# A change to a kernel

A Trainium2 kernel in Tile for eight cores. Each change is traced through the code before it is run; then its result is given, and at the end why.

## The inputs

From the reference program:

~~~python
kernel_name = 'mk_sandwich_d1_jaxref_r8_be3f50'
~~~

The reference program's inputs, by name, type and shape, before any split over the cores:

~~~text
L0_attn_x: bfloat16 [8, 1024, 128]
L0_attn_Wq: bfloat16 [512, 128]
L0_attn_Wk: bfloat16 [512, 128]
L0_attn_Wv: bfloat16 [512, 128]
L0_attn_Wo: bfloat16 [128, 512]
L0_ffn_router_prob: bfloat16 [4, 256, 4]
L0_ffn_norm_w: bfloat16 [128]
L0_ffn_norm_b: bfloat16 [128]
L0_ffn_q_w: bfloat16 [128, 128]
L0_ffn_q_b: bfloat16 [128]
L0_ffn_k_w: bfloat16 [128, 128]
L0_ffn_k_b: bfloat16 [128]
L0_ffn_v_w: bfloat16 [128, 128]
L0_ffn_v_b: bfloat16 [128]
L0_ffn_o_w: bfloat16 [128, 128]
L0_ffn_o_b: bfloat16 [128]
~~~

## The kernel

This version passes the check below.

~~~python
import numpy as np
import ml_dtypes
from concourse import mybir
import concourse.bass as bass
F32 = mybir.dt.float32
BF = mybir.dt.bfloat16
ALU = mybir.AluOpType
ACTF = mybir.ActivationFunctionType
AX = mybir.AxisListType
EPS = 1e-5
SHIFT_SLACK = 60.0 * 128.0 ** 0.5
def input_shard_spec():
    return {"L0_attn_x": (("core_a", "core_b", "hbm"), None, None)}
C_IDENT, C_PERM, C_PLACE, C_HMASK, C_TRI, C_CENTER = 0, 128, 256, 512, 516, 644
C_END = C_CENTER + 512
def _consts():
    ident = np.eye(128, dtype=np.float32)
    perm = np.zeros((128, 128), np.float32)
    for j in range(128):
        perm[j ^ 8, j] = 1.0
    place = np.zeros((2, 128, 128), np.float32)
    for g in range(2):
        for h in range(4):
            for r in range(16):
                place[g, 64 * g + 16 * h + r, 32 * h + r] = 1.0
    hmask = np.zeros((128, 4), np.float32)
    for h in range(4):
        hmask[32 * h:32 * h + 32, h] = 1.0
    tri = np.zeros((128, 2, 64), np.float32)
    for a in range(2):
        for p in range(64):
            tri[: min(128, 2 * p + a + 1), a, p] = 1.0
    center = np.zeros((128, 4, 128), np.float32)
    for e in range(4):
        m = 128 >> e
        center[:m, e, :] = -1.0 / 128.0
        center[:m, e, :m] += np.eye(m)
    mats = np.concatenate([ident, perm, place[0], place[1], hmask, tri.reshape(128, 128),
                           center.reshape(128, 512)], axis=1)
    small = np.zeros((128, 8), np.float32)
    for e in range(4):
        small[: 128 >> e, e] = 1.0
    for h in range(4):
        small[32 * h + 16, 4] = 1.0
    small[:, 5] = -0.5
    d = np.arange(128) % 32
    inv = 1.0 / 10000.0 ** (2.0 * d / 64.0)
    ang = inv[:, None] * np.arange(1024)[None, :]
    sign = np.where((np.arange(128) % 64) < 32, -1.0, 1.0)[:, None]
    cos = np.cos(ang).reshape(128, 4, 1, 256)
    sin = (np.sin(ang) * sign).reshape(128, 4, 1, 256)
    rope = np.concatenate([cos, sin], axis=2)
    bf = ml_dtypes.bfloat16
    return mats.astype(bf), small.astype(np.float32), rope.astype(bf)
class _Buf:
    def __init__(self, kind, pool, bufs, shape, dt):
        self.kind, self.pool, self.bufs, self.shape, self.dt = kind, pool, bufs, shape, dt
        self.ops, self.tile = [], None
    def alloc(self):
        self.tile = self.pool.tile(self.shape, self.dt, name=self.kind, tag=self.kind, bufs=self.bufs)
    def __getitem__(self, k):
        return self.tile[k]
class _Op:
    def __init__(self, engs, fn, ready, anchor, name):
        self.engs, self.fn, self.ready, self.anchor, self.name = engs, fn, ready, anchor, name
        self.preds, self.succs, self.bufs = set(), set(), []
        self.end = self.eng = None
UNITS = [(c, p) for c in range(4) for p in range(4)]
ALL2 = [("2", e, g, [j]) for j in range(0, 8) for e, g in ((0, 0), (0, 1), (1, 0))]
ALL2 += [("2", 2, 0, [j, j + 1]) for j in (0, 2, 4, 6)]
ALL2 += [("2", 3, 0, [0, 1, 2, 3]), ("2", 3, 0, [4, 5, 6, 7])]
LAG, RESERVE, RATE, T0, DT = 6, 0, (0, 2, 2, 2), 9.0, 0.9
ROT = 1
LAT = {"P": 0.22, "A": 0.2, "V": 0.16, "G": 0.14, "D": 2.2}
BIAS = {"P": 0.0, "A": 0.0, "V": 0.5, "G": 0.0, "D": 0.0}
SELF = {"P": 0.0, "A": 0.06, "V": 0.07, "G": 0.07, "D": 0.0}
class _Graph:
    def __init__(self):
        self.ops, self.writer, self.readers = [], {}, {}
    def op(self, engs, fn, r=(), w=(), ready=0.0, anchor=None, name=""):
        o = _Op(engs, fn, ready, anchor, name)
        for k in list(r) + list(w):
            b = k[0] if isinstance(k, tuple) else k
            if isinstance(b, _Buf) and b not in o.bufs:
                o.bufs.append(b)
                b.ops.append(o)
        for k in r:
            if k in self.writer:
                o.preds.add(self.writer[k])
            self.readers.setdefault(k, set()).add(o)
        for k in w:
            if k in self.writer:
                o.preds.add(self.writer[k])
            o.preds |= self.readers.get(k, set())
            self.writer[k] = o
            self.readers[k] = set()
        o.preds.discard(o)
        for p in o.preds:
            p.succs.add(o)
        self.ops.append(o)
        return o
    def schedule(self, horizon):
        ops = self.ops
        for o in reversed(ops):
            c = min(o.engs.values())
            lst = (o.anchor if o.anchor is not None else horizon) - (0.0 if o.anchor is not None else c)
            for s in o.succs:
                lst = min(lst, s.lst - c - 0.2)
            o.lst = lst
        free = {"P": 0.0, "A": 0.0, "V": 0.0, "G": 0.0, "D": 0.0}
        allocs = {}
        todo = list(ops)
        order = []
        npred = {o: len(o.preds) for o in ops}
        avail = [o for o in ops if not npred[o]]
        ndone = 0
        while avail:
            best = {}
            for o in avail:
                slot = 0.0
                for b in o.bufs:
                    prev = allocs.setdefault(b.kind, [])
                    if b not in prev and len(prev) >= b.bufs:
                        slot = max([slot] + [99e9 if x.end is None else x.end + LAT[x.eng] for x in prev[-b.bufs].ops])
                if slot > 1e9:
                    continue
                opt = None
                for e, c in o.engs.items():
                    t = max(o.ready, slot, free[e])
                    for p in o.preds:
                        t = max(t, p.end + (SELF[e] if p.eng == e else LAT[p.eng]))
                    if opt is None or t + c + BIAS[e] < opt[0] + opt[2] + BIAS[opt[1]]:
                        opt = (t, e, c)
                best.setdefault(opt[1], []).append((opt[0], o.lst, opt[2], o))
            assert best, [o.name or hex(id(o)) for o in avail]
            pick = None
            for e, cand in best.items():
                t0 = min(x[0] for x in cand)
                x = min((x for x in cand if x[0] <= t0 + 0.1), key=lambda x: (x[1], x[0]))
                if pick is None or x[0] < pick[1][0]:
                    pick = (e, x)
            e, (t, _, c, o) = pick
            o.eng, o.start, o.end = e, t, t + c
            free[e] = o.end
            o.new = [b for b in o.bufs if b not in allocs[b.kind]]
            for b in o.new:
                allocs[b.kind].append(b)
            order.append(o)
            avail.remove(o)
            for s in o.succs:
                npred[s] -= 1
                if not npred[s]:
                    avail.append(s)
        assert len(order) == len(ops), [o.name for o in ops if o.end is None][:20]
        return order
def kernel(tc, ins, outs):
    nc = tc.nc
    out = outs[0]
    PS = bass.MemoryType.PSUM
    mats_np, small_np, rope_np = _consts()
    mats_d = nc.inline_tensor(mats_np, "k_mats")
    small_d = nc.inline_tensor(small_np, "k_small")
    rope_d = nc.inline_tensor(rope_np.reshape(128, 2048), "k_rope")
    with (
        tc.tile_pool(name="const", bufs=1) as cp,
        tc.tile_pool(name="work", bufs=2) as wp,
        tc.tile_pool(name="ps_s", bufs=2, space=PS) as ps_s,
        tc.tile_pool(name="ps_mm", bufs=2, space=PS) as ps_mm,
        tc.tile_pool(name="ps_a1", bufs=1, space=PS) as ps_a1,
        tc.tile_pool(name="ps_a2", bufs=1, space=PS) as ps_a2,
    ):
        every = [cp.tile([128, 8, 256], BF, name=f"every{e}") for e in range(4)]
        with (
            tc.collective(replica_groups=[list(range(8))], shared_outs=[t[:] for t in every], sems=4) as cc,
            tc.manual_schedule(engines={mybir.EngineType.PE, mybir.EngineType.Activation, mybir.EngineType.DVE,
                                        mybir.EngineType.Pool}),
        ):
            _program(tc, ins, out, (mats_d, small_d, rope_d), cp, wp, ps_s, ps_mm, ps_a1, ps_a2, every, cc)
def _program(tc, ins, out, consts, cp, wp, ps_s, ps_mm, ps_a1, ps_a2, every, cc):
    nc = tc.nc
    mats_d, small_d, rope_d = consts
    V, A, G, T, SP = nc.vector, nc.scalar, nc.gpsimd, nc.tensor, nc.sync
    ENG = {"A": A, "V": V, "G": G, "P": T, "D": SP}
    nosync = mybir.DependencyInfo(mybir.DependencyClass.NoSync, mybir.DependencyReason.DATA)
    graph = _Graph()
    op = graph.op
    def mm(shape, dt=F32):
        return _Buf("mm", ps_mm, 2, shape, dt)
    def wk(kind, shape, dt, bufs):
        return _Buf(kind, wp, bufs, shape, dt)
    def cA(n):
        return 0.05 + n * 0.000833
    def cV(n, rate=1, ptr=False):
        return (n / rate + (125 if ptr else 65)) / 960.0
    def cP(*ns):
        return sum(max(0.03, n / 2000.0) for n in ns)
    def copy(eng, o, i):
        if eng is A:
            A.copy(o, i)
        else:
            eng.tensor_copy(out=o, in_=i)
    def affine(eng, o, i, scale, bias):
        if eng is A:
            A.activation(o, i, ACTF.Identity, bias=bias, scale=1.0 if scale is None else scale)
        elif scale is None:
            eng.tensor_scalar(out=o, in0=i, scalar1=bias, scalar2=None, op0=ALU.add)
        else:
            eng.tensor_scalar(out=o, in0=i, scalar1=scale, scalar2=bias, op0=ALU.mult, op1=ALU.add)
    x_sb = cp.tile([128, 4, 2, 128], BF, name="x_sb")
    x_v = ins["L0_attn_x"][0].rearrange("(c p t) e -> c p (t e)", p=128, t=2)
    mats = cp.tile([128, C_END], BF, name="mats")
    w_nat = {n: cp.tile([128, 4, 128], BF, name="nat_" + n) for n in ("Wq", "Wk", "Wv")}
    def load_w(eng, n):
        eng.dma_start(out=w_nat[n][:].rearrange("p t e -> p (t e)"),
                      in_=ins["L0_attn_" + n][:, :].rearrange("(p t) e -> p (t e)", t=4))
    rope = cp.tile([128, 4, 2, 256], BF, name="rope")
    rope_dv = rope_d[:, :].rearrange("p (c k t) -> p c k t", c=4, k=2)
    wo_nat = cp.tile([128, 512], BF, name="nat_Wo")
    small = cp.tile([128, 8], F32, name="small")
    f_nat = cp.tile([128, 4, 128], BF, name="f_nat")
    cols = cp.tile([128, 5], BF, name="cols")
    SP.dma_start(out=x_sb[:, 0].rearrange("p t e -> p (t e)"), in_=x_v[0])
    A.dma_start(out=mats[:, 0:256], in_=mats_d[:, 0:256])
    G.dma_start(out=small[:], in_=small_d[:, :])
    load_w(SP, "Wq")
    load_w(A, "Wk")
    SP.dma_start(out=rope[:, 0:1], in_=rope_dv[:, 0:1])
    load_w(A, "Wv")
    SP.dma_start(out=mats[:, 256:C_END], in_=mats_d[:, 256:C_END])
    SP.dma_start(out=x_sb[:, 1].rearrange("p t e -> p (t e)"), in_=x_v[1])
    SP.dma_start(out=rope[:, 1:4], in_=rope_dv[:, 1:4])
    for c in range(2, 4):
        SP.dma_start(out=x_sb[:, c].rearrange("p t e -> p (t e)"), in_=x_v[c])
    SP.dma_start(out=wo_nat[:], in_=ins["L0_attn_Wo"][:, :])
    for i, n in enumerate(("q", "k", "v", "o")):
        SP.dma_start(out=f_nat[:, i, :], in_=ins[f"L0_ffn_{n}_w"][:, :])
    with nc.allow_non_contiguous_dma(reason="tiny bias vectors"):
        for i, n in enumerate(("norm_w", "norm_b", "q_b", "v_b", "o_b")):
            SP.dma_start(out=cols[:, i:i + 1], in_=ins["L0_ffn_" + n][:].unsqueeze(1))
    R_X = [2.5, 5.5, 7.5, 8.0]
    R_ID, R_W, R_ROPE, R_LATE = 3.0, {"Wq": 3.3, "Wk": 3.7, "Wv": 4.5}, [4.0, 7.0, 7.0, 7.0], 12.0
    ident = mats[:, C_IDENT:C_IDENT + 128]
    perm = mats[:, C_PERM:C_PERM + 128]
    place = [mats[:, C_PLACE:C_PLACE + 128], mats[:, C_PLACE + 128:C_PLACE + 256]]
    hmask = mats[:, C_HMASK:C_HMASK + 4]
    tri = mats[:, C_TRI:C_TRI + 128]
    center = mats[:, C_CENTER:C_CENTER + 512]
    expo = small[:, 5:6]
    NQ = 6
    qbd = [cp.tile([128, 2, 256], BF, name=f"qbd{k}") for k in range(NQ)]
    zeros = cp.tile([128, 512], BF, name="zeros")
    vaug = cp.tile([128, 8, 8, 65], BF, name="vaug")
    v2aug = cp.tile([128, 8, 8, 17], BF, name="v2aug")
    kT = [cp.tile([128, 1024], BF, name=f"kT{p}") for p in range(4)]
    k2T = cp.tile([128, 2, 1024], BF, name="k2T")
    negA = [cp.tile([128, 2, 128], BF, name=f"negA{i}") for i in range(2)]
    attn2 = [cp.tile([128, 2, 128], BF, name=f"attn2_{e}") for e in range(4)]
    recs = cp.tile([128, 64 + 30], F32, name="recs")
    ptl = [cp.tile([128, 2, 512], BF, name=f"ptl{i}") for i in range(3)]
    acc2 = ps_a2.tile([128, 30, 17], F32, name="acc2")
    warm = cp.tile([128, 8], F32, name="warm")
    def zero(t, pat):
        return lambda e: e.memset(t[:].rearrange(pat).bitcast(F32), 0.0)
    qix = {(c, p): (4 * p + c) % NQ for c in range(4) for p in range(4)}
    op({"V": 0.3}, zero(zeros, "p t -> p t"), w=["zeros"])
    for i in range(NQ):
        op({"V": 0.3, "G": 0.25}, zero(qbd[i], "p b t -> p (b t)"), w=[("q", i), ("qh", i)])
    op({"A": 1.4}, lambda e: A.activation(warm[:], zeros[:, 0:8], ACTF.Exp), r=["zeros"])
    op({"G": 0.3}, lambda e: G.memset(vaug[:, :, :, 64:65], 1.0), w=[("v", j) for j in range(8)])
    for i in range(3):
        op({"G": 0.3}, lambda e, i=i: G.memset(ptl[i][:, 1].rearrange("p (b t) -> p b t", b=4)[:, :, 0:64], 0.0),
           w=[("ptl", i)])
    op({"G": 0.3}, lambda e: G.memset(v2aug[:, :, :, 16:17], 1.0), w=[("v2", j) for j in range(8)])
    for i in range(2):
        op({"G": 0.14}, zero(negA[i], "p a t -> p (a t)"), w=[("negA", i)])
    for e_ in range(1, 4):
        op({"G": 0.14}, zero(attn2[e_], "p a t -> p (a t)"), w=[("attn2", e_)])
    op({"P": 0.45}, lambda e: T.matmul(acc2[:].rearrange("p a d -> p (a d)"), lhsT=zeros[:, 0:128], rhs=zeros[:, 0:510],
                                       start=True, stop=False, skip_group_check=True), r=["zeros"], w=["acc2"])
    def stats(src_key, src_fn, tag, centered=False):
        st, mv = wk("st" + tag, [128, 2, 6], F32, 2), wk("mv" + tag, [128, 2, 2], F32, 4)
        for a in range(2):
            op({"V": cV(128)}, lambda e, a=a: V.bn_stats(out=st[:, a, :], in_=src_fn(a)), r=[src_key], w=[st] if a == 0 else [(st, 1)])
        for a in range(2):
            op({"V": 0.075}, lambda e, a=a: V.bn_aggr(out=mv[:, a, :], in_=st[:, a, :]),
               r=[st, (st, 1)], w=[mv] if a == 0 else [(mv, 1)])
        return mv
    def rsqrt(src, tag, s1, s2, bufs=4):
        va, r = wk("va" + tag, [128, 2], F32, 2), wk("r" + tag, [128, 2], F32, bufs)
        if s2 is None:
            op({"V": 0.07}, lambda e: V.tensor_scalar(out=va[:], in0=src[:, :, 1], scalar1=s1, scalar2=None, op0=ALU.add),
               r=[src, (src, 1)], w=[va])
        else:
            op({"V": 0.07}, lambda e: V.tensor_scalar(out=va[:], in0=src[:, :, 1], scalar1=s1, scalar2=s2,
                                                      op0=ALU.mult, op1=ALU.add), r=[src, (src, 1)], w=[va])
        op({"G": 0.66}, lambda e: G.tensor_tensor(out=r[:], in0=va[:], in1=expo.to_broadcast([128, 2]), op=ALU.pow),
           r=[va], w=[r], ready=3.5)
        return r
    xnT = [cp.tile([128, 256], BF, name=f"xnT{c}") for c in range(4)]
    wT = {}
    def ln(c):
        xc = x_sb[:, c]
        op({"D": 0.0}, lambda e: None, w=[("x", c)], ready=R_X[c] - 2.2)
        mv = stats(("x", c), lambda a: xc[:, a, :], "x")
        r = rsqrt(mv, "x", EPS, None)
        xn = wk("xn", [128, 2, 128], BF, 2)
        for a in range(2):
            op({"V": 0.22, "G": 0.57}, lambda e, a=a: e.tensor_scalar(out=xn[:, a, :], in0=xc[:, a, :], scalar1=mv[:, a, 0:1],
                                                           scalar2=r[:, a:a + 1], op0=ALU.subtract, op1=ALU.mult),
               r=[("x", c), mv, (mv, 1), r], w=[xn] if a == 0 else [(xn, 1)])
        pt = mm([128, 2, 128], BF)
        def tr(e):
            for a in range(2):
                T.transpose(pt[:, a, :], xn[:, a, :], ident)
        op({"P": cP(128, 128)}, tr, r=[xn, (xn, 1)], w=[pt], ready=R_ID)
        op({"A": cA(256), "V": cV(256)}, lambda e: copy(e, xnT[c][:].rearrange("e (p a) -> e a p", a=2), pt[:]),
           r=[pt], w=[("xnT", c)], name=f"xnT{c}")
    def wt(name, idm, suffix):
        pt = mm([128, 4, 128], BF)
        def tr(e):
            for t in range(4):
                T.transpose(pt[:, t, :], w_nat[name][:, t, :], idm)
        op({"P": cP(128, 128, 128, 128)}, tr, w=[pt], ready=max(R_ID, R_W[name]))
        w = wT[name + suffix] = cp.tile([128, 512], BF, name="T_" + name + suffix)
        op({"A": cA(512), "V": cV(512)}, lambda e: copy(e, w[:].rearrange("e (p t) -> e t p", t=4), pt[:]), r=[pt],
           w=[("w", name + suffix)], name="w" + name + suffix)
    def qk(c, p):
        sl = slice(128 * p, 128 * p + 128)
        ta, tb = (wk(n, [128, 2, 256], BF, 4) for n in ("ta", "tb"))
        if c < ROT:
            for k, (sfx, t) in enumerate((("", ta), ("R", tb))):
                pa = mm([128, 2, 256])
                def proj(e, pa=pa, sfx=sfx):
                    T.matmul(pa[:, 0, :], lhsT=wT["Wq" + sfx][:, sl], rhs=xnT[c][:], start=True, stop=True)
                    T.matmul(pa[:, 1, :], lhsT=wT["Wk" + sfx][:, sl], rhs=xnT[c][:], start=True, stop=True)
                op({"P": cP(256, 256)}, proj, r=[("w", "Wq" + sfx), ("w", "Wk" + sfx), ("xnT", c)], w=[pa],
                   name=f"proj{c}{p}")
                op({"V": cV(512)}, lambda e, pa=pa, t=t, k=k: V.tensor_tensor(
                    out=t[:], in0=pa[:], in1=rope[:, c, k:k + 1, :].to_broadcast([128, 2, 256]), op=ALU.mult),
                   r=[pa], w=[t], ready=R_ROPE[c], name=f"rope{c}{p}")
        else:
            pa = mm([128, 2, 256])
            qs, qw = (wk(n, [128, 2, 256], BF, 4) for n in ("qs", "qw"))
            def proj(e):
                T.matmul(pa[:, 0, :], lhsT=wT["Wq"][:, sl], rhs=xnT[c][:], start=True, stop=True)
                T.matmul(pa[:, 1, :], lhsT=wT["Wk"][:, sl], rhs=xnT[c][:], start=True, stop=True)
            op({"P": cP(256, 256)}, proj, r=[("w", "Wq"), ("w", "Wk"), ("xnT", c)], w=[pa], name=f"proj{c}{p}")
            op({"A": cA(512), "V": cV(512)}, lambda e: copy(e, qs[:], pa[:]), r=[pa], w=[qs], name=f"qkev{c}{p}")
            def swap(e):
                for i in range(4):
                    SP.dma_start(out=qw[32 * i:32 * i + 32], in_=qs[32 * (i ^ 1):32 * (i ^ 1) + 32])
            op({"D": 0.3}, swap, r=[qs], w=[qw], name=f"swap{c}{p}")
            for k, (src, t) in enumerate(((qs, ta), (qw, tb))):
                op({"V": cV(512, 2), "G": 1.24}, lambda e, src=src, t=t, k=k: e.tensor_tensor(
                    out=t[:], in0=src[:], in1=rope[:, c, k:k + 1, :].to_broadcast([128, 2, 256]), op=ALU.mult),
                   r=[src], w=[t], ready=R_ROPE[c], name=f"rope{c}{p}")
        op({"V": cV(256, 2), "G": 0.62}, lambda e: e.tensor_tensor(
            out=kT[p][:, 256 * c:256 * c + 256], in0=ta[:, 1, :], in1=tb[:, 1, :], op=ALU.add), r=[ta, tb],
           w=[("k", c, p)])
        for b in range(2):
            rs = slice(64 * b, 64 * b + 64)
            op({"V": cV(256, 2), "G": 0.62}, lambda e, b=b, rs=rs: e.tensor_tensor(
                out=qbd[qix[c, p]][rs, b, :], in0=ta[rs, 0, :], in1=tb[rs, 0, :], op=ALU.add),
               r=[ta, tb], w=[("q", qix[c, p])] if b == 0 else [("qh", qix[c, p])])
    def vproj(c):
        for a in range(2):
            pv = mm([128, 8, 64])
            op({"P": cP(512)}, lambda e, pv=pv, a=a: T.matmul(
                pv[:].rearrange("p h d -> p (h d)"), lhsT=xnT[c][:, 128 * a:128 * a + 128], rhs=wT["Wv"][:],
                start=True, stop=True), r=[("xnT", c), ("w", "Wv")], w=[pv])
            op({"A": cA(512), "V": cV(512)}, lambda e, pv=pv, a=a: copy(e, vaug[:, 2 * c + a, :, 0:64], pv[:]),
               r=[pv], w=[("v", 2 * c + a)])
    woT = cp.tile([128, 4, 128], BF, name="woT")
    fT = cp.tile([128, 5, 128], BF, name="fT")
    owT = cp.tile([128, 4, 128], BF, name="owT")
    qbias = cp.tile([128, 2], F32, name="qbias")
    colf = cp.tile([128, 5], F32, name="colf")
    wseg = cp.tile([128, 3, 4], F32, name="wseg")
    obB = cp.tile([128, 128], BF, name="obB")
    def late():
        op({"D": 0.0}, lambda e: None, w=["late"], ready=R_LATE - 2.2)
        pt = mm([128, 4, 128])
        def f(e):
            for t in range(4):
                T.matmul(pt[:, t, :], lhsT=wo_nat[:, 128 * t:128 * t + 128], rhs=center[:, 0:128], start=True, stop=True)
        op({"P": cP(128, 128, 128, 128)}, f, r=["late"], w=[pt])
        op({"A": cA(512), "V": cV(512)}, lambda e: copy(e, woT[:], pt[:]), r=[pt], w=["woT"])
        pt2 = mm([128, 5, 128], BF)
        def f2(e):
            for g in range(2):
                T.transpose(pt2[:, g, :], f_nat[:, 0, :], place[g])
                T.transpose(pt2[:, 2 + g, :], f_nat[:, 1, :], place[g])
            T.transpose(pt2[:, 4, :], f_nat[:, 2, :], ident)
        op({"P": cP(128) * 5}, f2, r=["late"], w=[pt2])
        op({"A": cA(640), "V": cV(640)}, lambda e: copy(e, fT[:], pt2[:]), r=[pt2], w=["fT"])
        pt3 = mm([128, 512])
        op({"P": cP(512)}, lambda e: T.matmul(pt3[:], lhsT=f_nat[:, 3, :], rhs=center, start=True, stop=True),
           r=["late"], w=[pt3])
        op({"A": cA(512), "V": cV(512)}, lambda e: copy(e, owT[:].rearrange("p a d -> p (a d)"), pt3[:]), r=[pt3], w=["owT"])
        pb = mm([128, 2])
        def f4(e):
            for g in range(2):
                T.matmul(pb[:, g:g + 1], lhsT=place[g], rhs=cols[:, 2:3], start=True, stop=True)
        op({"P": 0.1}, f4, r=["late"], w=[pb])
        op({"V": 0.07}, lambda e: V.tensor_copy(out=qbias[:], in_=pb[:]), r=[pb], w=["qbias"])
        op({"V": 0.07}, lambda e: V.tensor_copy(out=colf[:], in_=cols[:]), r=["late"], w=["colf"])
        for i in range(3):
            k = (0, 1, 3)[i]
            op({"V": 0.12}, lambda e, i=i, k=k: V.tensor_scalar(out=wseg[:, i, :], in0=small[:, 0:4], scalar1=colf[:, k:k + 1],
                                                           scalar2=None, op0=ALU.mult), r=["colf"], w=[("wseg", i)])
        op({"V": 0.1, "G": 0.3}, lambda e: e.tensor_copy(out=obB[:], in_=cols[:, 4:5].to_broadcast([128, 128])),
           r=["late"], w=["obB"])
    nlast = [0]
    def step1(c, p, jj, anchor, acc):
        last = jj == 2 * c
        q = qbd[qix[c, p]][:]
        s = _Buf("s", ps_s, 2, [128, 2, 512], F32)
        keys = [("k", c_, p) for c_ in sorted({jj // 2, c})]
        def qkf(e):
            for u in range(2):
                kt = kT[p][:, 128 * (jj + u):128 * (jj + u) + 128]
                if last and u == 1:
                    T.matmul(s[:, 1, 0:256].rearrange("p (b a t) -> p b a t", b=2, a=2), lhsT=kt,
                             rhs=q[:, :, 128:256].rearrange("p b (t a) -> p b a t", a=2), start=True, stop=True)
                else:
                    T.matmul(s[:, u, :].rearrange("p (b a t) -> p b a t", b=2, a=2), lhsT=kt,
                             rhs=q.rearrange("p b (t a) -> p b a t", a=2), start=True, stop=True)
        op({"P": cP(512, 256) if last else cP(512, 512)}, qkf, r=[("q", qix[c, p]), ("qh", qix[c, p])] + keys, w=[s],
           name=f"qk{c}{p}{jj}")
        if last:
            i = nlast[0] % 3
            nlast[0] += 1
            t = ptl[i]
            hi = t[:, 1].rearrange("p (b a t) -> p b a t", b=2, a=2)[:, :, :, 64:128]
            lo = t[:, 0].rearrange("p (b a t) -> p b a t", b=2, a=2)[:, :, :, 0:64]
            op({"A": cA(512)}, lambda e: A.activation(t[:, 0], s[:, 0, :], ACTF.Exp, scale=0.125), r=[s],
               w=[("ptl", i)], anchor=anchor)
            op({"A": cA(256)}, lambda e: A.activation(
                hi, s[:, 1, 0:256].rearrange("p (b a t) -> p b a t", b=2, a=2), ACTF.Exp, scale=0.125), r=[s],
               w=[("ptlh", i)], anchor=anchor)
            mk = tri.rearrange("p (a t) -> p a t", a=2).unsqueeze(1).to_broadcast([128, 2, 2, 64])
            op({"V": cV(256, 2), "G": 0.6}, lambda e: e.tensor_tensor(out=lo, in0=lo, in1=mk, op=ALU.mult),
               w=[("ptl", i)])
            op({"V": cV(256, 2), "G": 0.6}, lambda e: e.tensor_tensor(out=hi, in0=hi, in1=mk, op=ALU.mult),
               w=[("ptlh", i)])
            rd = [("ptl", i), ("ptlh", i)]
            pt = t
        else:
            pt = wk("pt", [128, 2, 512], BF, 8)
            op({"A": cA(1024)}, lambda e: A.activation(pt[:], s[:], ACTF.Exp, scale=0.125), r=[s], w=[pt], anchor=anchor)
            rd = [pt]
        def pvf(e):
            first = None
            for u in range(2):
                j = jj + u
                for b in range(2):
                    for a in range(2):
                        o0 = 256 * b + 128 * a
                        m_ = T.matmul(acc[:, 2 * a + b, :], lhsT=pt[:, u, o0:o0 + 128], rhs=vaug[:, j, 2 * p + b, :],
                                      start=(j == 0 and a == 0 and b == 0), stop=last and u == 1, skip_group_check=True)
                        if j == 0:
                            if first is None:
                                first = m_
                            else:
                                tc.add_manual_dep(m_.ins, first.ins.name, nosync, reason="bank clear first")
        op({"P": 0.3}, pvf, r=rd + [("v", jj), ("v", jj + 1), "a1"], w=[acc], name=f"pv{c}{p}{jj}")
    def fin(c, p, acc):
        rec = recs[:, 16 * c + 4 * p:16 * c + 4 * p + 4]
        at = wk("at", [128, 4, 64], BF, 16)
        op({"V": 0.1}, lambda e: V.reciprocal(out=rec, in_=acc[:, :, 64]), r=[acc], w=[("rec", c, p)])
        op({"V": cV(256)}, lambda e: V.tensor_tensor(out=at[:], in0=acc[:, :, 0:64],
                                                     in1=rec.unsqueeze(2).to_broadcast([128, 4, 64]), op=ALU.mult),
           r=[acc, ("rec", c, p)], w=[at, "a1"])
        pt = mm([128, 2, 128], BF)
        def tr(e):
            for a in range(2):
                T.transpose(pt[:, a, :], at[:, 2 * a:2 * a + 2, :].rearrange("p b d -> p (b d)"), ident)
        op({"P": cP(128, 128)}, tr, r=[at], w=[pt])
        aT = wk(f"aT{p}", [128, 2, 128], BF, 4)
        op({"A": cA(256), "V": cV(256, 2)}, lambda e: copy(e, aT[:], pt[:]), r=[pt], w=[aT])
        return aT
    x1k, tck = {}, {}
    k0bd = cp.tile([128, 2, 4, 64], BF, name="k0bd")
    q2bd = {}
    def post(c, aTs):
        po = mm([128, 2, 128])
        def f(e):
            for a in range(2):
                for p in range(4):
                    T.matmul(po[:, a, :], lhsT=aTs[p][:, a, :], rhs=woT[:, p, :], start=(p == 0), stop=(p == 3))
        op({"P": cP(128) * 8}, f, r=aTs + ["woT"], w=[po], name=f"oproj{c}")
        mv = stats(po, lambda a: po[:, a, :], "o")
        r = rsqrt(mv, "o", EPS, None)
        x1 = x1k[c] = cp.tile([128, 2, 128], F32, name=f"x1_{c}")
        for a in range(2):
            op({"V": 0.263}, lambda e, a=a: V.scalar_tensor_tensor(
                out=x1[:, a, :], in0=po[:, a, :], scalar=r[:, a:a + 1], in1=x_sb[:, c, a, :], op0=ALU.mult, op1=ALU.add),
               r=[po, r, ("x", c)], w=[("x1", c, a)])
        op({"V": 0.0}, lambda e: None, r=[("x1", c, 0), ("x1", c, 1)], w=[("x1", c)])
        mt = stats(("x1", c), lambda a: x1[:, a, :], "t")
        rz = rsqrt(mt, "z", 1.0 + EPS, EPS * EPS)
        z = wk("z", [128, 2, 128], BF, 2)
        for a in range(2):
            op({"V": 0.256}, lambda e, a=a: e.tensor_scalar(out=z[:, a, :], in0=x1[:, a, :], scalar1=mt[:, a, 0:1],
                                                            scalar2=rz[:, a:a + 1], op0=ALU.subtract, op1=ALU.mult),
               r=[("x1", c), mt, (mt, 1), rz], w=[z] if a == 0 else [(z, 1)])
        pz = mm([128, 2, 128], BF)
        def tr(e):
            for a in range(2):
                T.transpose(pz[:, a, :], z[:, a, :], ident)
        op({"P": cP(128, 128)}, tr, r=[z, (z, 1)], w=[pz])
        zT = wk("zT", [128, 256], BF, 4)
        op({"A": cA(256), "V": cV(256, 1, True)}, lambda e: affine(
            e, zT[:], pz[:].rearrange("p a t -> p (a t)"), wseg[:, 0, c:c + 1], wseg[:, 1, c:c + 1]),
           r=[pz, ("wseg", 0), ("wseg", 1)], w=[zT], name=f"zT{c}")
        rt = rsqrt(mt, "t", EPS, None)
        tc_ = tck[c] = cp.tile([128, 2, 128], F32, name=f"tc{c}")
        for a in range(2):
            op({"V": 0.256, "G": 0.57}, lambda e, a=a: e.tensor_scalar(
                out=tc_[:, a, :], in0=x1[:, a, :], scalar1=mt[:, a, 0:1], scalar2=rt[:, a:a + 1], op0=ALU.subtract,
                op1=ALU.mult), r=[("x1", c), mt, (mt, 1), rt], w=[("tc", c, a)])
        nh = 8 >> c
        hh = min(nh, 4)
        pk = mm([128, 2, 256])
        def kf(e):
            for g in range(2):
                T.matmul(pk[:, g, :], lhsT=fT[:, 2 + g, :], rhs=zT[:], start=True, stop=True)
        op({"P": cP(256, 256)}, kf, r=[zT, "fT"], w=[pk])
        op({"A": cA(512), "V": cV(512, 1, True)}, lambda e: affine(
            e, k2T[:, :, 256 * c:256 * c + 256], pk[:], None, small[:, 4:5]), r=[pk], w=[("k2", c)])
        pv = mm([128, 2, 8, 16])
        def vf(e):
            for a in range(2):
                T.matmul(pv[:, a].rearrange("p h d -> p (h d)"), lhsT=zT[:, 128 * a:128 * a + 128], rhs=fT[:, 4, :],
                         start=True, stop=True)
        op({"P": cP(128, 128)}, vf, r=[zT, "fT"], w=[pv])
        op({"A": cA(256), "V": cV(256)}, lambda e: copy(e, v2aug[:, 2 * c:2 * c + 2, :, 0:16], pv[:]),
           r=[pv], w=[("v2", 2 * c), ("v2", 2 * c + 1)])
        if c == 0:
            for g in range(2):
                op({"G": 0.6}, lambda e, g=g: G.tensor_tensor(
                    out=k0bd[:, g], in0=k2T[:, g, 0:64].unsqueeze(1).to_broadcast([128, 4, 64]),
                    in1=hmask.unsqueeze(2).to_broadcast([128, 4, 64]), op=ALU.mult), r=[("k2", 0)], w=[("k0bd", g)])
        for g in range((nh + 3) // 4):
            pq, qp = mm([128, 256]), wk("qp", [128, 256], BF, 5)
            op({"P": cP(256)}, lambda e, pq=pq, g=g: T.matmul(pq[:], lhsT=fT[:, g, :], rhs=zT[:], start=True, stop=True),
               r=[zT, "fT"], w=[pq])
            op({"A": cA(256), "V": cV(256, 1, True)}, lambda e, pq=pq, qp=qp, g=g: affine(
                e, qp[:], pq[:], None, qbias[:, g:g + 1]), r=[pq, "qbias"], w=[qp])
            mx = wk("mx", [128, 2, 4], F32, 5)
            s0 = mm([128, 2, 4, 64])
            def s0f(e, s0=s0, qp=qp, g=g):
                for a in range(2):
                    T.matmul(s0[:, a, 0:hh, :].rearrange("p h k -> p (h k)"), lhsT=qp[:, 128 * a:128 * a + 128],
                             rhs=k0bd[:, g, 0:hh, :].rearrange("p h k -> p (h k)"), start=True, stop=True)
            op({"P": cP(64 * hh, 64 * hh)}, s0f, r=[qp, ("k0bd", g)], w=[s0])
            op({"V": cV(128 * hh)}, lambda e, s0=s0, mx=mx: V.tensor_reduce(
                out=mx[:, :, 0:hh], in_=s0[:, :, 0:hh, :], axis=AX.X, op=ALU.max), r=[s0], w=[mx])
            na = negA[g]
            op({"V": 0.07}, lambda e, mx=mx, na=na: V.tensor_scalar(
                out=na[:].rearrange("p a (h r) -> p a h r", h=4)[:, :, 0:hh, 16], in0=mx[:, :, 0:hh],
                scalar1=-1.0, scalar2=-SHIFT_SLACK, op0=ALU.mult, op1=ALU.add), r=[mx], w=[("negA", g)])
            pq2 = mm([128, 256])
            def qf(e, pq2=pq2, g=g, na=na):
                T.matmul(pq2[:], lhsT=fT[:, g, :], rhs=zT[:], start=True, stop=False, skip_group_check=True)
                for a in range(2):
                    T.matmul(pq2[:, 128 * a:128 * a + 128], lhsT=na[:, a, :], rhs=ident, start=False, stop=(a == 1),
                             skip_group_check=True)
            op({"P": cP(256, 128, 128)}, qf, r=[zT, "fT", ("negA", g)], w=[pq2])
            qb = q2bd[c, g] = cp.tile([128, hh, 256], BF, name=f"q2bd{c}_{g}")
            op({"V": cV(256 * hh, 1, True)}, lambda e, pq2=pq2, qb=qb, g=g: V.scalar_tensor_tensor(
                out=qb[:], in0=pq2[:].unsqueeze(1).to_broadcast([128, hh, 256]), scalar=qbias[:, g:g + 1],
                in1=hmask[:, 0:hh].unsqueeze(2).to_broadcast([128, hh, 256]), op0=ALU.add, op1=ALU.mult),
               r=[pq2, "qbias"], w=[("q2", c, g)], name=f"q2bd{c}{g}")
    abase = [0, 16, 24, 28]
    def step2(e_, g, js, anchor):
        nh = 8 >> e_
        hh = min(nh, 4)
        w = hh * 256
        tot = w * len(js)
        s = _Buf("s", ps_s, 2, [128, 2, 512], F32)
        pt = wk("pt", [128, 2, 512], BF, 8)
        def qkf(e):
            qv = q2bd[e_, g][:].rearrange("p h t -> p (h t)")
            sv = s[:].rearrange("p u t -> p (u t)")
            for i, j in enumerate(js):
                for n0 in range(0, w, 512):
                    n1 = min(n0 + 512, w)
                    T.matmul(sv[:, i * w + n0:i * w + n1], lhsT=k2T[:, g, 128 * j:128 * j + 128], rhs=qv[:, n0:n1],
                             start=True, stop=True, skip_group_check=True)
        op({"P": tot / 2000.0}, qkf, r=[("q2", e_, g)] + [("k2", j // 2) for j in js[::2]], w=[s])
        op({"A": cA(tot)}, lambda e: A.activation(pt[:].rearrange("p u t -> p (u t)")[:, 0:tot],
                                                  s[:].rearrange("p u t -> p (u t)")[:, 0:tot], ACTF.Exp,
                                                  scale=128.0 ** -0.5), r=[s], w=[pt], anchor=anchor)
        def pvf(e):
            pv = pt[:].rearrange("p u t -> p (u t)")
            for i, j in enumerate(js):
                for h in range(hh):
                    for a in range(2):
                        o0 = i * w + 256 * h + 128 * a
                        T.matmul(acc2[:, abase[e_] + a * nh + 4 * g + h, :], lhsT=pv[:, o0:o0 + 128],
                                 rhs=v2aug[:, j, 4 * g + h, :], start=False, stop=(j == 7), skip_group_check=True)
        op({"P": 0.026 * tot / 128}, pvf, r=[pt, "acc2"] + [("v2", j) for j in js] + [("acc2", e_)])
    out_v = out[:, :, :].rearrange("r (c p a) e -> c p r (a e)", p=128, a=2)
    stg = [cp.tile([128, 256], BF, name=f"stg{e}") for e in range(4)]
    def seg(e_):
        nh = 8 >> e_
        n = 2 * nh
        ac = acc2[:, abase[e_]:abase[e_] + n, :]
        rec = recs[:, 64 + abase[e_]:64 + abase[e_] + n]
        op({"V": 0.1}, lambda e: V.reciprocal(out=rec, in_=ac[:, :, 16]), r=["acc2"], w=[("acc2", e_)])
        op({"V": cV(16 * n)}, lambda e: V.tensor_tensor(
            out=attn2[e_][:, :, 0:16 * nh].rearrange("p a (h d) -> p a h d", h=nh),
            in0=ac[:, :, 0:16].rearrange("p (a h) d -> p a h d", a=2),
            in1=rec.rearrange("p (a h) -> p a h", a=2).unsqueeze(3).to_broadcast([128, 2, nh, 16]), op=ALU.mult),
           r=[("acc2", e_)], w=[("attn2", e_)])
        pt, aT = mm([128, 2, 128], BF), wk("a2T", [128, 2, 128], BF, 2)
        def tr(e):
            for a in range(2):
                T.transpose(pt[:, a, :], attn2[e_][:, a, :], ident)
        op({"P": cP(128, 128)}, tr, r=[("attn2", e_)], w=[pt])
        op({"A": cA(256), "V": cV(256, 1, True)}, lambda e: affine(e, aT[:], pt[:], None, wseg[:, 2, e_:e_ + 1]),
           r=[pt, ("wseg", 2)], w=[aT])
        po = mm([128, 2, 128])
        def of(e):
            for a in range(2):
                T.matmul(po[:, a, :], lhsT=obB[:], rhs=center[:, 128 * e_:128 * e_ + 128], start=True, stop=False)
                T.matmul(po[:, a, :], lhsT=aT[:, a, :], rhs=owT[:, e_, :], start=False, stop=True)
        op({"P": cP(128) * 4}, of, r=[aT, "obB", "owT"], w=[po])
        gt = wk("gt", [128, 2, 128], F32, 2)
        op({"V": cV(256)}, lambda e: V.tensor_tensor(out=gt[:], in0=po[:], in1=tck[e_][:], op=ALU.add),
           r=[po, ("tc", e_, 0), ("tc", e_, 1)], w=[gt])
        mv = stats(gt, lambda a: gt[:, a, :], "g")
        r = rsqrt(mv, "g", EPS, None)
        for a in range(2):
            op({"V": 0.263}, lambda e, a=a: V.scalar_tensor_tensor(
                out=stg[e_][:, 128 * a:128 * a + 128], in0=gt[:, a, :], scalar=r[:, a:a + 1], in1=x1k[e_][:, a, :],
                op0=ALU.mult, op1=ALU.add), r=[gt, r, ("x1", e_)], w=[("stg", e_, a)])
        op({"G": 0.1}, lambda e: cc.remote_dma_broadcast_einops(
            every[e_][:], stg[e_][:], remote_sem=cc.sems[e_], repeat="R p f -> S p R f"),
           r=[("stg", e_, 0), ("stg", e_, 1)], w=["bc", ("every", e_)])
        def fin_(e):
            cc.wait_inc(cc.sems[e_], 16, acquire=[every[e_][:]])
            SP.dma_start(out=out_v[e_], in_=every[e_][:])
        op({"D": 3.0}, fin_, r=[("every", e_)])
    ln(0)
    wt("Wq", ident, "")
    wt("Wk", ident, "")
    wt("Wq", perm, "R")
    wt("Wk", perm, "R")
    plan, queue, wait = [], [], []
    for i, (c, p) in enumerate(UNITS):
        for jj in range(0, 2 * c + 2, 2):
            plan.append(("1", c, p, jj))
            for k in list(wait):
                wait.remove(k)
                if k[0] > 1:
                    wait.append((k[0] - 1, k[1]))
                else:
                    d = k[1]
                    queue += [q for q in ALL2 if max(q[1], q[3][-1] // 2) == d]
            if RATE[c] and len(plan) % RATE[c] == 0 and len(queue) > RESERVE:
                plan.append(queue.pop(0))
        if all((c, p_) in UNITS[:i + 1] for p_ in range(4)):
            wait.append((LAG, c))
    rest = [q for q in ALL2 if q not in plan]
    rest.sort(key=lambda q: (max(q[1], q[3][-1] // 2) == 3, q[1]))
    plan += rest
    when, t = {}, T0
    for q in plan:
        when[repr(q)] = t
        t += DT
    aTs = {}
    seen = set()
    def stage2(c):
        post(c, [aTs[c, p] for p in range(4)])
        for q in plan:
            if q[0] == "2" and max(q[1], q[3][-1] // 2) == c:
                step2(q[1], q[2], q[3], when[repr(q)])
    for c, p in UNITS:
        if c and c not in seen:
            ln(c)
        qk(c, p)
        if not seen:
            wt("Wv", ident, "")
        if c not in seen:
            vproj(c)
        seen.add(c)
        acc = _Buf("a1", ps_a1, 1, [128, 4, 65], F32)
        for jj in range(0, 2 * c + 2, 2):
            step1(c, p, jj, when[repr(("1", c, p, jj))], acc)
        aTs[c, p] = fin(c, p, acc)
        if (c, p) == UNITS[2]:
            late()
        if all((c, p_) in aTs for p_ in range(4)):
            stage2(c)
    for e_ in range(4):
        seg(e_)
    for o in graph.schedule(t + 12.0):
        for b in o.new:
            b.alloc()
        o.fn(ENG[o.eng])
~~~

## The check

Each version is built for the chip and then run in the instruction-level simulator with its race detector on. The run must end, and the outputs must be finite and agree with the reference within bounds. A version can fail by a data race, a semaphore race, a deadlock, NaN or inf, wrong values, a read of memory that it has not written, or a refusal by the build. The simulator fills memory that was never written with NaN and refuses most reads of bytes that still belong to an earlier tile. Tile gives a tile its slot at its first write; tiles of one tag take their slots in the order in which the code first writes them, while other ready work may be reordered; a deadlock over slots is found when the kernel is built.

## Change 1, to the kernel above

~~~diff
--- before.py
+++ after.py
@@ -71,7 +71,8 @@
 ALL2 += [("2", 3, 0, [0, 1, 2, 3]), ("2", 3, 0, [4, 5, 6, 7])]
 LAG, RESERVE, RATE, T0, DT = 6, 0, (0, 2, 2, 2), 9.0, 0.9
 ROT = 1
-LAT = {"P": 0.22, "A": 0.2, "V": 0.16, "G": 0.14, "D": 2.2}
+GROUP = 2
+LAT = {"P": 0.22, "A": 0.2, "V": 0.16, "G": 0.14, "D": 1.9}
 BIAS = {"P": 0.0, "A": 0.0, "V": 0.5, "G": 0.0, "D": 0.0}
 SELF = {"P": 0.0, "A": 0.06, "V": 0.07, "G": 0.07, "D": 0.0}
 class _Graph:
@@ -324,6 +325,23 @@
         w = wT[name + suffix] = cp.tile([128, 512], BF, name="T_" + name + suffix)
         op({"A": cA(512), "V": cV(512)}, lambda e: copy(e, w[:].rearrange("e (p t) -> e t p", t=4), pt[:]), r=[pt],
            w=[("w", name + suffix)], name="w" + name + suffix)
+    swapped = {}
+    def swap_group(c, pg):
+        qs, qw = (wk(n, [128, GROUP, 2, 256], BF, 6 // GROUP) for n in ("qs", "qw"))
+        for i in range(GROUP):
+            pa = mm([128, 2, 256])
+            sl = slice(128 * (GROUP * pg + i), 128 * (GROUP * pg + i) + 128)
+            def proj(e, pa=pa, sl=sl):
+                T.matmul(pa[:, 0, :], lhsT=wT["Wq"][:, sl], rhs=xnT[c][:], start=True, stop=True)
+                T.matmul(pa[:, 1, :], lhsT=wT["Wk"][:, sl], rhs=xnT[c][:], start=True, stop=True)
+            op({"P": cP(256, 256)}, proj, r=[("w", "Wq"), ("w", "Wk"), ("xnT", c)], w=[pa], name=f"proj{c}{pg}")
+            op({"A": cA(512), "V": cV(512)}, lambda e, pa=pa, i=i: copy(e, qs[:, i], pa[:]), r=[pa], w=[(qs, i)],
+               name=f"qkev{c}{pg}")
+        def swap(e):
+            for i in range(4):
+                SP.dma_start(out=qw[32 * i:32 * i + 32], in_=qs[32 * (i ^ 1):32 * (i ^ 1) + 32])
+        op({"D": 2.2}, swap, r=[(qs, i) for i in range(GROUP)], w=[qw], name=f"swap{c}{pg}")
+        return qs, qw
     def qk(c, p):
         sl = slice(128 * p, 128 * p + 128)
         ta, tb = (wk(n, [128, 2, 256], BF, 4) for n in ("ta", "tb"))
@@ -339,21 +357,13 @@
                     out=t[:], in0=pa[:], in1=rope[:, c, k:k + 1, :].to_broadcast([128, 2, 256]), op=ALU.mult),
                    r=[pa], w=[t], ready=R_ROPE[c], name=f"rope{c}{p}")
         else:
-            pa = mm([128, 2, 256])
-            qs, qw = (wk(n, [128, 2, 256], BF, 4) for n in ("qs", "qw"))
-            def proj(e):
-                T.matmul(pa[:, 0, :], lhsT=wT["Wq"][:, sl], rhs=xnT[c][:], start=True, stop=True)
-                T.matmul(pa[:, 1, :], lhsT=wT["Wk"][:, sl], rhs=xnT[c][:], start=True, stop=True)
-            op({"P": cP(256, 256)}, proj, r=[("w", "Wq"), ("w", "Wk"), ("xnT", c)], w=[pa], name=f"proj{c}{p}")
-            op({"A": cA(512), "V": cV(512)}, lambda e: copy(e, qs[:], pa[:]), r=[pa], w=[qs], name=f"qkev{c}{p}")
-            def swap(e):
-                for i in range(4):
-                    SP.dma_start(out=qw[32 * i:32 * i + 32], in_=qs[32 * (i ^ 1):32 * (i ^ 1) + 32])
-            op({"D": 0.3}, swap, r=[qs], w=[qw], name=f"swap{c}{p}")
+            if (c, p // GROUP) not in swapped:
+                swapped[c, p // GROUP] = swap_group(c, p // GROUP)
+            (qs, qw), i = swapped[c, p // GROUP], p % GROUP
             for k, (src, t) in enumerate(((qs, ta), (qw, tb))):
                 op({"V": cV(512, 2), "G": 1.24}, lambda e, src=src, t=t, k=k: e.tensor_tensor(
-                    out=t[:], in0=src[:], in1=rope[:, c, k:k + 1, :].to_broadcast([128, 2, 256]), op=ALU.mult),
-                   r=[src], w=[t], ready=R_ROPE[c], name=f"rope{c}{p}")
+                    out=t[:], in0=src[:, i], in1=rope[:, c, k:k + 1, :].to_broadcast([128, 2, 256]), op=ALU.mult),
+                   r=[src, (src, i)], w=[t], ready=R_ROPE[c], name=f"rope{c}{p}")
         op({"V": cV(256, 2), "G": 0.62}, lambda e: e.tensor_tensor(
             out=kT[p][:, 256 * c:256 * c + 256], in0=ta[:, 1, :], in1=tb[:, 1, :], op=ALU.add), r=[ta, tb],
            w=[("k", c, p)])
~~~

### Trace

1. The diff, hunk by hunk.
- Constants: adds `GROUP = 2` and changes `LAT["D"]` from 2.2 to 1.9. Only the list scheduler's modelled times depend on the latter.
- New `swapped` and `swap_group`: tags "qs" and "qw" become `[128, GROUP, 2, 256]` BF with `6 // GROUP` = 3 bufs. They were `[128, 2, 256]` with 4. Two PSUM "mm" tiles per group, two evacuations, and one op of four SP DMAs with modelled cost 2.2.
- `qk`, else branch: the per-unit projection, evacuation and swap go. The rope products now read `src[:, i]`, with keys `src` and `(src, i)`.

2. Latency constant. Can a smaller `LAT["D"]` let a reader run before its DMA? `schedule` uses `LAT` only in `t = max(t, p.end + ...)` and in `slot`. The emitted program is `b.alloc()` followed by `o.fn(ENG[o.eng])`, and the semaphores come from actual tile accesses. A wrong estimate changes order and idle time, not a wait. The dummy ops in `ln` and `late` keep `- 2.2`, so their modelled readers may start 0.3 earlier. Those loads are issued at the top and tracked on `x_sb`, `wo_nat` and the rest, so this closes.

3. Group indices. Groups exist for c = 1, 2, 3 and pg = 0, 1, six in all. Trip (1,0): the dict lacks (1,0), so `swap_group(1, 0)` runs with i = 0, 1 and `sl` = 0:128, 128:256. At (1,1) the key (1,0) is found and i = 1. Middle trip (2,2): key (2,1), `sl` = 256:384 and 384:512. Last trip (3,3): key (3,1), i = 1, columns 384:512. Slice i therefore holds p = 2·pg + i, the same 128 weight columns as the removed `sl`. Both operands of each projection match the old ones.

4. Late binding. The functions run after the whole graph is built, so which `i`, `pa` and `sl` do they see? `proj` binds `pa=pa, sl=sl`; the evacuation binds `pa=pa, i=i`. `swap` has its own local `i` from its `for`. The rope lambda binds `src, t, k` but takes `i` from `qk`'s frame. There `i` is assigned once per call, and neither the `k` loop nor `for b in range(2)` rebinds it. Each `qk` call has its own frame, so p = 1 keeps i = 1.

5. Who writes before the first read? Evacuations write `(qs, 0)` and `(qs, 1)`. `swap` reads `[(qs, i) for i in range(GROUP)]`, so it has both as preds. The rope product from `qs` reads `(qs, i)`, whose writer is its own evacuation; key `qs` alone has no writer and adds nothing. The product from `qw` reads `qw`, whose writer is `swap`; `(qw, i)` has no writer. In `_Graph.op`, `b = k[0]` registers the buffer for tuple keys too, so every evacuation, swap and rope op is in `qs.ops` or `qw.ops`, and the slot test covers all of them.

6. Bytes moved by the swap. `qw[32 * i:32 * i + 32]` is [32, 2, 2, 256], or 2 KiB per partition. For i = 0, 1, 2, 3 the sources start at partitions 32, 0, 96, 64: all 128 rows of both slices are written. Dim 0 alone steps partitions, as the Trainium skill's SBUF and DMA pages require, and the two sides have equal shapes. The source and destination tiles are distinct. SP issues plain bf16-to-bf16 copies, with no cast. Each DMA has 32 partitions, with row runs far below the 65,535-descriptor limit.

7. Operand legality. The evacuation copies PSUM [128, 2, 256] F32 into SBUF `qs[:, i]` of the same shape, on ScalarE or VectorE. The rope product has `src[:, i]` [128, 2, 256] and the broadcast rope, both SBUF from partition 0. A shared start quadrant avoids the VectorE hang in the Trainium skill's vector page. GpSimd gets no PSUM operand here: the evacuation allows only "A" and "V". A projection writes `pa` as two 256-column F32 halves, 2 KiB, exactly one bank. Its two `start=True` groups each finish in a single matmul, so the second clearing bits does not lose the first's data.

8. Space. "qs" plus "qw" go from 2·4·1024 = 8192 to 2·3·2048 = 12288 bytes per partition. The const pool adds up to roughly 97 KiB and the work pool to under 60 KiB, against about 208 KiB. PSUM is untouched: s 4 banks, mm 2, a1 1, a2 1. It fits.

9. Slot deadlock, the main risk. A `proj` takes an "mm" slot without checking "qs". With three groups in flight, both projections of the fourth group could hold both mm slots while their evacuations wait. Does releasing the oldest "qs" ever need an mm slot?
- Group (2,1) waits for `qs` of (1,0). That is read by its swap and the two k = 0 products, which need "ta" slots left by c = 0 units. Those c = 0 adds need q slots; only (0,3) reuses one (index 0), after the qk of (0,0), which reads `qbd` and `kT` and uses "s", not mm.
- Group (3,0) waits for (1,1), whose products likewise take ta slots after c = 0.
- Group (3,1) waits for (2,0), whose products take ta slots of c = 1. Of those only (1,3) waits on q index 1, for the qk of (1,0). That may wait for "s", hence for exps and `ptl`, hence for PV ops of c = 0 on `vaug` chunks 0 and 1, produced long before by `vproj(0)`.

No chain returns to mm in those natural orders.

10. The ta/tb pairing. The k = 0 product can take a "ta" before the swap ends, so could four ta holders all be blocked? At most six units hold `qs` slots. In the window from (1,0) to (2,1), only (1,3) depends on a q user in the window; from (2,0) to (3,1), only (2,3) does. The others finish their adds once their swap lands, so four mutually blocked holders do not form when groups start in roughly ascending order. The exact greedy order is not traced here. The `assert best` would stop a stuck schedule while building.

11. Queue order. `order` appends an op only when its preds and its slot's previous users are scheduled, so it is a topological order of data and slot edges. The issue orders on PE, ScalarE, VectorE and GpSimd follow it and add no cycle. SP's swap waits for both evacuations, which depend on no later SP work of the same group. The output DMAs and `wait_inc` depend on the final segments, behind every swap.

12. Weighing. No fault was found. The riskiest new access is the rope product reading `qw[:, i]`; it closes on `op({"D": 2.2}, swap, r=[(qs, i) for i in range(GROUP)], w=[qw], ...)`, which fills both slices, with key `qw` in the reader's list. The remaining doubt is the greedy slot order of step 9, where a stuck build would be a deadlock. The forecast is a pass.

Verdict before the run: it passes the check (chance of passing: 86 in 100).

### Result

The version passed the check.

## Why change 1 passed

A near version read memory that it had not written, or went out of bounds:

~~~text
concourse.bass_interp.WorkerFailure: Worker process crashed during simulation: 1 (exit code 1), 2 (exit code 1), 3 (exit code 1), 4 (exit code 1), 5 (exit code 1), 6 (exit code 1), 7 (exit code 1), 8 (exit code 1)
Worker 1 raised ValueError: qs_429: access pattern [[32768, 2], [1, 16384]] at element offset 16384, with 2-byte elements, spans bytes [0, 32768) of each partition, counted from the tensor's first byte there, but the tensor's bytes there are [0, 1024). On trn2 a run past the end does not wrap into the next partition: it lands on whatever is allocated after the tensor in the same one. Keep the access inside the tensor, or allocate one tensor that covers the whole range
[cut]
~~~

From that version to this one (the hunks that bear on the fault; one other is left out):

~~~diff
--- before.py
+++ after.py
@@ -325,4 +326,21 @@
         op({"A": cA(512), "V": cV(512)}, lambda e: copy(e, w[:].rearrange("e (p t) -> e t p", t=4), pt[:]), r=[pt],
            w=[("w", name + suffix)], name="w" + name + suffix)
+    swapped = {}
+    def swap_group(c, pg):
+        qs, qw = (wk(n, [128, GROUP, 2, 256], BF, 6 // GROUP) for n in ("qs", "qw"))
+        for i in range(GROUP):
+            pa = mm([128, 2, 256])
+            sl = slice(128 * (GROUP * pg + i), 128 * (GROUP * pg + i) + 128)
+            def proj(e, pa=pa, sl=sl):
+                T.matmul(pa[:, 0, :], lhsT=wT["Wq"][:, sl], rhs=xnT[c][:], start=True, stop=True)
+                T.matmul(pa[:, 1, :], lhsT=wT["Wk"][:, sl], rhs=xnT[c][:], start=True, stop=True)
+            op({"P": cP(256, 256)}, proj, r=[("w", "Wq"), ("w", "Wk"), ("xnT", c)], w=[pa], name=f"proj{c}{pg}")
+            op({"A": cA(512), "V": cV(512)}, lambda e, pa=pa, i=i: copy(e, qs[:, i], pa[:]), r=[pa], w=[(qs, i)],
+               name=f"qkev{c}{pg}")
+        def swap(e):
+            for i in range(4):
+                SP.dma_start(out=qw[32 * i:32 * i + 32], in_=qs[32 * (i ^ 1):32 * (i ^ 1) + 32])
+        op({"D": 2.2}, swap, r=[(qs, i) for i in range(GROUP)], w=[qw], name=f"swap{c}{pg}")
+        return qs, qw
     def qk(c, p):
         sl = slice(128 * p, 128 * p + 128)
@@ -340,20 +358,11 @@
                    r=[pa], w=[t], ready=R_ROPE[c], name=f"rope{c}{p}")
         else:
-            pa = mm([128, 2, 256])
-            qs, qw = (wk(n, [128, 2, 256], BF, 4) for n in ("qs", "qw"))
-            def proj(e):
-                T.matmul(pa[:, 0, :], lhsT=wT["Wq"][:, sl], rhs=xnT[c][:], start=True, stop=True)
-                T.matmul(pa[:, 1, :], lhsT=wT["Wk"][:, sl], rhs=xnT[c][:], start=True, stop=True)
-            op({"P": cP(256, 256)}, proj, r=[("w", "Wq"), ("w", "Wk"), ("xnT", c)], w=[pa], name=f"proj{c}{p}")
-            op({"A": cA(512), "V": cV(512)}, lambda e: copy(e, qs[:], pa[:]), r=[pa], w=[qs], name=f"qkev{c}{p}")
-            def swap(e):
-                for h in range(2):
-                    SP.dma_start(out=qw[:].rearrange("(b h r) k t -> h b r (k t)", b=2, h=2)[h],
-                                 in_=qs[:].rearrange("(b h r) k t -> h b r (k t)", b=2, h=2)[1 - h])
-            op({"D": 1.15}, swap, r=[qs], w=[qw], name=f"swap{c}{p}")
+            if (c, p // GROUP) not in swapped:
+                swapped[c, p // GROUP] = swap_group(c, p // GROUP)
+            (qs, qw), i = swapped[c, p // GROUP], p % GROUP
             for k, (src, t) in enumerate(((qs, ta), (qw, tb))):
                 op({"V": cV(512, 2), "G": 1.24}, lambda e, src=src, t=t, k=k: e.tensor_tensor(
-                    out=t[:], in0=src[:], in1=rope[:, c, k:k + 1, :].to_broadcast([128, 2, 256]), op=ALU.mult),
-                   r=[src], w=[t], ready=R_ROPE[c], name=f"rope{c}{p}")
+                    out=t[:], in0=src[:, i], in1=rope[:, c, k:k + 1, :].to_broadcast([128, 2, 256]), op=ALU.mult),
+                   r=[src, (src, i)], w=[t], ready=R_ROPE[c], name=f"rope{c}{p}")
         op({"V": cV(256, 2), "G": 0.62}, lambda e: e.tensor_tensor(
             out=kT[p][:, 256 * c:256 * c + 256], in0=ta[:, 1, :], in1=tb[:, 1, :], op=ALU.add), r=[ta, tb],
~~~

The swap is the place that could most easily have broken. The rope product of `qw` reads what four DMAs write, and those must exchange blocks of 32 partitions. The line that keeps it right is `SP.dma_start(out=qw[32 * i:32 * i + 32], in_=qs[32 * (i ^ 1):32 * (i ^ 1) + 32])`. Each operand moves partitions through dim 0 only, and the four trips fill all 128 rows of both `GROUP` slices before `qw` is read.

The near version instead used `qs[:].rearrange("(b h r) k t -> h b r (k t)", b=2, h=2)[1 - h]`. There b is the leading dim. With 512 elements per partition, b steps 64 rows (32768 elements), and r with (k t) becomes one run of 32 × 512 = 16384 elements. The message prints exactly `[[32768, 2], [1, 16384]]` at offset 16384, the block that starts at partition 32. It spans 32768 bytes of a partition where the tensor has 1024.

The deciding rule is on the Trainium skill's SBUF and DMA pages: partitions come from dim 0 alone, and a later run goes on inside the same partition. The message states the second half: a run past the end does not wrap into the next partition.

The grouping itself holds because the swap reads `[(qs, i) for i in range(GROUP)]`, and because the build found a schedule for the three-slot tags.

On a chip. No chip run of this version is shown, and a pass in the simulator leaves that open.

The trace in hindsight. The forecast was right. Step 6 decided it: it checked that "Dim 0 alone steps partitions", which is the property the near version lacked, and that all 128 rows are written. Steps 3 to 5 closed the slice indices, the late-bound `i` and the keys.

Step 8 is false in "the work pool to under 60 KiB". Its tags add up to 65,120 bytes, about 63.6 KiB, of which `pt` takes 16,384 and `qs` with `qw` 12,288. With about 97 KiB of constants the total is near 160 KiB, so the conclusion stands.

Steps 9 and 10 left the greedy order untraced. The pass settles that doubt for this build: `assert best` did not stop it, and no slot deadlock was found.

To carry over. When a DMA exchanges partition blocks of an SBUF tile, work out the access pattern after any rearrange and check that only dim 0 steps partitions; separate slices of 32 partitions, as here, keep that true when the tile gains a group dimension.
